# A change to a kernel

A Trainium2 kernel in Tile. Each change is traced through the code before it is run; then its result is given, and at the end why.

## The reference

~~~python
import numpy as np
import jax
import jax.numpy as jnp
def _softmax(x, axis=-1):
    return jax.nn.softmax(x, axis=axis)
def _gelu(x):
    return jax.nn.gelu(x, approximate=True)
def _silu(x):
    return jax.nn.silu(x)
def _sigmoid(x):
    return jax.nn.sigmoid(x)
def _layernorm(x, axis=-1, eps=1e-05):
    m = jnp.mean(x, axis=axis, keepdims=True)
    v = jnp.var(x, axis=axis, keepdims=True)
    return (x - m) / jnp.sqrt(v + eps)
def _scatter_add(tgt, idx, src, axis=0):
    return tgt.at[idx].add(src)
def _segment_sum(src, seg, n):
    return jax.ops.segment_sum(src, seg, n)
kernel_name = 'mk_gnn_resnorm_d1_gnn_r8_304728'
def setup_inputs(seed: int=0):
    np.random.seed(seed)
    _w = jnp.asarray
    def _rec_inputs():
        import jax
        import jax.numpy as jnp
        _gk = jax.random.key(seed)
        x = -0.000202 + 1 * jax.random.normal(jax.random.fold_in(_gk, 1), (12500, 64), jnp.float32)
        src = jax.random.randint(jax.random.fold_in(_gk, 2), (400000,), 0, 12500, jnp.int32)
        dst = jax.random.randint(jax.random.fold_in(_gk, 3), (400000,), 0, 12500, jnp.int32)
        _o = jnp.argsort(dst, stable=True)
        src = src[_o]
        dst = dst[_o]
        edge_attr_16 = 0.000196303 + 1.00016 * jax.random.normal(jax.random.fold_in(_gk, 11), (400000, 16), jnp.float32)
        return (x, src, dst, edge_attr_16)
    x, src, dst, edge_attr_16 = _rec_inputs()
    def _L0_gnn_setup():
        import jax, jax.numpy as jnp
        import numpy as np
        N_NODES = 12500
        N_EDGES = 200000
        HIDDEN = 64
        EDGE_DIM = 16
        key = jax.random.key(seed)
        ks = jax.random.split(key, 9)
        x = jax.random.normal(ks[0], (N_NODES, HIDDEN), dtype=jnp.float32)
        edge_index = jax.random.randint(ks[1], (2, N_EDGES), 0, N_NODES, dtype=jnp.int32)
        edge_attr = jax.random.normal(ks[2], (N_EDGES, EDGE_DIM), dtype=jnp.float32)
        s1 = 1.0 / np.sqrt(HIDDEN * 2 + EDGE_DIM)
        s2 = 1.0 / np.sqrt(HIDDEN)
        s3 = 1.0 / np.sqrt(HIDDEN * 2)
        W1 = jax.random.uniform(ks[3], (HIDDEN * 2 + EDGE_DIM, HIDDEN), jnp.float32, -s1, s1)
        b1 = jax.random.uniform(ks[4], (HIDDEN,), jnp.float32, -s1, s1)
        W2 = jax.random.uniform(ks[5], (HIDDEN, HIDDEN), jnp.float32, -s2, s2)
        b2 = jax.random.uniform(ks[6], (HIDDEN,), jnp.float32, -s2, s2)
        W3 = jax.random.uniform(ks[7], (HIDDEN * 2, HIDDEN), jnp.float32, -s3, s3)
        b3 = jax.random.uniform(ks[8], (HIDDEN,), jnp.float32, -s3, s3)
        return {'x': x, 'edge_index': edge_index, 'edge_attr': edge_attr, 'W1': W1, 'b1': b1, 'W2': W2, 'b2': b2, 'W3': W3, 'b3': b3}
    _L0_gnn_all = _L0_gnn_setup()
    _L0_gnn_in = {k: v for k, v in _L0_gnn_all.items() if k in ('W1', 'b1', 'W2', 'b2', 'W3', 'b3')}
    del _L0_gnn_all
    return {'x': x, 'src': src, 'dst': dst, 'edge_attr_16': edge_attr_16, 'L0_gnn_W1': _L0_gnn_in['W1'], 'L0_gnn_b1': _L0_gnn_in['b1'], 'L0_gnn_W2': _L0_gnn_in['W2'], 'L0_gnn_b2': _L0_gnn_in['b2'], 'L0_gnn_W3': _L0_gnn_in['W3'], 'L0_gnn_b3': _L0_gnn_in['b3']}
def reference(x, src, dst, edge_attr_16, L0_gnn_W1, L0_gnn_b1, L0_gnn_W2, L0_gnn_b2, L0_gnn_W3, L0_gnn_b3):
    import jax
    import jax.numpy as jnp
    def _L0_gnn_ref(x, edge_index, edge_attr, W1, b1, W2, b2, W3, b3):
        import jax, jax.numpy as jnp
        import numpy as np
        N_NODES = 12500
        N_EDGES = 200000
        HIDDEN = 64
        EDGE_DIM = 16
        src, dst = (edge_index[0], edge_index[1])
        m_in = jnp.concatenate([x[src], x[dst], edge_attr], axis=-1)
        h = jax.nn.silu(m_in @ W1 + b1)
        messages = jax.nn.silu(h @ W2 + b2)
        agg = jax.ops.segment_sum(messages, dst, num_segments=x.shape[0])
        node_in = jnp.concatenate([x, agg], axis=-1)
        return jax.nn.silu(node_in @ W3 + b3)
    edge_index = jnp.stack([src, dst])
    x = _layernorm(x + _L0_gnn_ref(x, edge_index, edge_attr_16, L0_gnn_W1, L0_gnn_b1, L0_gnn_W2, L0_gnn_b2, L0_gnn_W3, L0_gnn_b3), axis=-1)
    return x
_drawn_inputs = setup_inputs
def setup_inputs(seed=0):
    import zlib
    import numpy as np
    out = dict(_drawn_inputs(seed))
    spreads = {}
    factors = {}
    for name, (base, spread) in spreads.items():
        noise = np.random.default_rng([zlib.crc32(name.encode()), seed]).standard_normal(out[name].shape)
        drawn = base * np.exp(spread * noise) if base else spread * noise
        out[name] = jnp.asarray(drawn.astype(out[name].dtype))
    for name, factor in factors.items():
        out[name] = (out[name] * factor).astype(out[name].dtype)
    return out
~~~

## The kernel

This version passes the check below.

~~~python
from contextlib import ExitStack
import concourse.bass as bass
import concourse.tile as tile
from concourse import mybir
from concourse.bass import ds
from concourse.masks import make_identity
from concourse._compat import with_exitstack
F32 = mybir.dt.float32
I32 = mybir.dt.int32
AF = mybir.ActivationFunctionType
OP = mybir.AluOpType
AX = mybir.AxisListType
PSUM = bass.MemoryType.PSUM
DRAM = bass.MemoryType.DRAM
ENG = mybir.EngineType
P = 128
G = 4
CT = 24
OT = 8
W = 112
AHEAD = 3
RAW = 12
TABLES = 4
LAG = CT * P // 32
U = 125
NACC = 4
GAHEAD = 2
@with_exitstack
def kernel_body(
    ctx: ExitStack,
    tc: tile.TileContext,
    x: bass.AP,
    xt: bass.AP,
    src_c: bass.AP,
    dst_c: bass.AP,
    dst_row: bass.AP,
    attr_t: bass.AP,
    base: bass.AP,
    w1: bass.AP,
    b1: bass.AP,
    w2: bass.AP,
    b2: bass.AP,
    w3: bass.AP,
    b3: bass.AP,
    out: bass.AP,
    edges: int,
):
    nc = tc.nc
    N, D = x.shape
    const = ctx.enter_context(tc.tile_pool(name="const", bufs=1))
    dram = ctx.enter_context(tc.tile_pool(name="dram", bufs=1, space=DRAM))
    pa = dram.tile([N, D], F32, name="pa")
    badi = const.tile([1, 1], I32, name="badi")
    ident = const.tile([P, P], F32, name="ident")
    make_identity(nc, ident)
    with ExitStack() as inner:
        windows(inner, tc, ident, badi, pa, x, xt, src_c, dst_c, dst_row, attr_t, base, w1, b1, w2, b2, w3, b3, out, edges)
    flag = nc.values_load(badi[0:1, 0:1], min_val=0, max_val=2 * P,
                          skip_runtime_bounds_check_because="a count of partitions")
    with tc.If(flag > 0):
        general(tc, ident, x, xt, src_c, dst_c, dst_row, attr_t, w1, b1, w2, b2, w3, b3, out, edges)
def windows(ctx, tc, ident, badi, pa, x, xt, src_c, dst_c, dst_row, attr_t, base, w1, b1, w2, b2, w3, b3, out, edges):
    nc = tc.nc
    N, D = x.shape
    NP = xt.shape[1]
    A = attr_t.shape[0]
    TILES = edges // P
    NCH = base.shape[1]
    assert W + A == P and N + W <= NP
    const = ctx.enter_context(tc.tile_pool(name="fconst", bufs=1))
    fast = ctx.enter_context(tc.tile_pool(name="fast", bufs=1))
    sc = fast.tile([P, TILES], I32, name="sc")
    nc.sync.dma_start(sc[:, :CT], src_c[:, :CT])
    bi = fast.tile([1, NCH], I32, name="bi")
    nc.sync.dma_start(bi, base)
    dc = fast.tile([P, TILES], I32, name="dc")
    nc.sync.dma_start(dc[:, :CT], dst_c[:, :CT])
    w1ab = const.tile([D, 2, D], F32, name="w1ab")
    nc.sync.dma_start(w1ab, w1[0:2 * D, :].rearrange("(s k) m -> k s m", k=D))
    w1d = const.tile([P, P], F32, name="w1d")
    nc.vector.memset(w1d, 0.0)
    b1s = const.tile([P, 1], F32, name="b1s")
    w2d = const.tile([P, P], F32, name="w2d")
    nc.vector.memset(w2d, 0.0)
    w3s = const.tile([P, D], F32, name="w3s")
    for s in range(2):
        h = slice(s * D, (s + 1) * D)
        nc.scalar.dma_start(w1d[h, h], w1[0:D, :])
        nc.scalar.dma_start(b1s[h, :], b1.rearrange("(k o) -> k o", o=1))
        nc.scalar.dma_start(w2d[h, h], w2)
        nc.scalar.dma_start(w3s[h, :], w3[D:2 * D, :])
    w3x = const.tile([D + 1, D], F32, name="w3x")
    nc.scalar.dma_start(w3x[0:D, :], w3[0:D, :])
    nc.scalar.dma_start(w3x[D:D + 1, :], b3.rearrange("(o k) -> o k", o=1))
    b2r = const.tile([1, OT, D], F32, name="b2r")
    nc.scalar.dma_start(b2r, b2.rearrange("(o i k) -> o i k", o=1, i=1).to_broadcast([1, OT, D]))
    ones = const.tile([1, P], F32, name="ones")
    nc.vector.memset(ones, 1.0)
    onec = const.tile([P, 1], F32, name="onec")
    nc.vector.memset(onec, 1.0)
    zero = const.tile([P, 1], F32, name="zero")
    nc.vector.memset(zero, 0.0)
    pre = ctx.enter_context(tc.tile_pool(name="pre", bufs=2))
    mis = ctx.enter_context(tc.tile_pool(name="mis", bufs=2, space=PSUM))
    XC = 2048
    xqs = {}
    def table(c):
        n = min(4 * P, N - c)
        if c % XC == 0:
            xqs[0] = pre.tile([D, XC], F32, name="xq")
            w = min(XC, NP - c)
            nc.sync.dma_start(xqs[0][:, :w], xt[:, c:c + w])
        ps = mis.tile([P, 4, D], F32, name="mm")
        k = (n + P - 1) // P
        for i in range(k):
            o = c % XC + i * P
            nc.tensor.matmul(ps[:, i, :], xqs[0][:, o:o + P], w1ab[:, 0, :], start=True, stop=True)
        t = pre.tile([P, 4, D], F32, name="t")
        nc.vector.tensor_copy(t[:, :k], ps[:, :k])
        f = n // P
        if f:
            nc.scalar.dma_start(pa[c:c + f * P, :].rearrange("(i p) d -> p i d", p=P), t[:, :f])
        if n % P:
            nc.scalar.dma_start(pa[c + f * P:c + n, :], t[:n % P, f, :])
    agg = fast.tile([P, NP], F32, name="agg")
    bf = fast.tile([1, NCH], F32, name="bf")
    nc.vector.tensor_copy(bf, bi)
    rowi = fast.tile([P, W], I32, name="rowi")
    nc.gpsimd.iota(rowi, pattern=[[1, W]], base=0, channel_multiplier=0)
    row = fast.tile([P, W], F32, name="row")
    nc.vector.tensor_copy(row, rowi)
    coli = fast.tile([P, 1], I32, name="coli")
    nc.gpsimd.iota(coli, pattern=[[0, 1]], base=0, channel_multiplier=1)
    colf = fast.tile([P, 1], F32, name="colf")
    nc.vector.tensor_copy(colf, coli)
    wb = fast.tile([P, NCH], F32, name="wb")
    wps = ctx.enter_context(tc.tile_pool(name="wps", bufs=1, space=PSUM))
    wrow = wps.tile([P, 512], F32, name="wrow")
    wn = wrow[:, 3 * W:3 * W + NCH]
    assert 3 * W + NCH <= 512
    pb = mis.tile([P, NCH], F32, name="mm")
    nc.tensor.matmul(pb, ones, bf, start=True, stop=True)
    nc.vector.tensor_copy(wb, pb)
    nc.vector.tensor_scalar(wn, pb, colf, None, op0=OP.add)
    xw = []
    for k in range(3):
        t = fast.tile([P, D], F32, name=f"xw{k}")
        nc.sync.dma_start(t[W:P, :], w1[2 * D:2 * D + A, :])
        xw.append(t)
    octs = []
    for c in range(NCH):
        t1 = min(TILES, (c + 1) * CT)
        octs += [(c, t, min(OT, t1 - t), t == c * CT, t + OT >= t1) for t in range(c * CT, t1, OT)]
    with tc.tile_pool(name="gat", bufs=AHEAD + 2) as gat, tc.tile_pool(name="hot", bufs=3) as hot, \
            tc.tile_pool(name="work", bufs=2) as work, tc.tile_pool(name="win", bufs=2) as win, \
            tc.tile_pool(name="ps1", bufs=2, space=PSUM) as ps1, \
            tc.tile_pool(name="ps2", bufs=2, space=PSUM) as ps2, \
            tc.tile_pool(name="psa", bufs=1, space=PSUM) as psa, \
            tc.tile_pool(name="nx", bufs=2) as nx, tc.tile_pool(name="nv", bufs=1) as nv:
        got, loaded, made = {}, {}, {}
        winrow, winreg = {}, {}
        sums = psa.tile([P, 2, W], F32, name="pg")
        def gather(o):
            c, t0, n, first, last = octs[o]
            ga = gat.tile([P, OT, D], F32, name="ga")
            if n % 2:
                nc.vector.memset(ga[:, n, :], 0.0)
            for i in range(n):
                nc.gpsimd.indirect_dma_start(
                    out=ga[:, i, :], out_offset=None, in_=x if o < RAW else pa[:, :],
                    in_offset=bass.IndirectOffsetOnAxis(ap=sc[:, t0 + i:t0 + i + 1], axis=0))
            got[o] = ga
        def window(c):
            regs = nc.values_load(bi[0:1, c:c + 1], engines=(ENG.SP, ENG.DVE), min_val=0, max_val=N - 1,
                                  skip_runtime_bounds_check_because="dst names a node")
            winreg[c] = regs
            xr = win.tile([D, W], F32, name="xr")
            nc.sync.dma_start(xr, xt[:, ds(regs, W)])
            pw = mis.tile([P, D], F32, name="mm")
            nc.tensor.matmul(pw[0:W, :], xr, w1ab[:, 1, :], start=True, stop=True)
            nc.vector.tensor_copy(xw[c % 3][0:W, :], pw[0:W, :])
            r = wrow[:, c % 3 * W:(c % 3 + 1) * W]
            nc.vector.tensor_scalar(r, row, wb[:, c:c + 1], None, op0=OP.add)
            winrow[c] = r
        def load(o):
            c, t0, n, first, last = octs[o]
            n2 = n + n % 2
            e = slice(t0 * P, (t0 + n2) * P)
            dr = hot.tile([W, OT * P], I32, name="dr")
            nc.sync.dma_start(dr[:, :n2 * P], dst_row[:, e].to_broadcast([W, n2 * P]))
            oh = hot.tile([P, OT * P], F32, name="oh")
            nc.sync.dma_start(oh[W:P, :n2 * P], attr_t[:, e])
            loaded[o] = dr, oh
        def first_layer(o):
            c, t0, n, first, last = octs[o]
            n2 = n + n % 2
            k = n2 // 2
            ga = got.pop(o)
            dr, oh = loaded.pop(o)
            nc.vector.tensor_tensor(oh[0:W, :n2 * P], dr[:, :n2 * P], wn[0:W, c:c + 1].to_broadcast([W, n2 * P]),
                                    op=OP.is_equal)
            eh = hot.tile([P, OT, W], F32, name="eh")
            nc.vector.tensor_tensor(eh[:, :n], winrow[c][:, None, :].to_broadcast([P, n, W]),
                                    dc[:, t0:t0 + n, None].to_broadcast([P, n, W]), op=OP.is_equal)
            p1 = ps1.tile([P, OT // 2, P], F32, name="p1")
            ohv = oh.rearrange("p (i s e) -> p s i e", s=2, e=P)
            for s in range(2):
                nc.tensor.matmul(p1[s * D:(s + 1) * D, :k], xw[c % 3], ohv[:, s, :k], start=True, stop=False,
                                 skip_group_check=True)
            if o < RAW:
                pt = mis.tile([P, OT // 2, P], F32, name="mm")
                for i in range(k):
                    nc.tensor.matmul(pt[:, i, :], ga[:, 2 * i:2 * i + 2, :].rearrange("p s d -> p (s d)"), ident,
                                     start=True, stop=True)
                xg = work.tile([P, OT // 2, P], F32, name="xg")
                nc.vector.tensor_copy(xg[:, :k], pt[:, :k])
                nc.tensor.matmul(p1[:, :k], w1d, xg[:, :k], start=False, stop=True, skip_group_check=True)
            for i in range(k if o >= RAW else 0):
                nc.tensor.matmul(p1[:, i, :], ga[:, 2 * i:2 * i + 2, :].rearrange("p s d -> p (s d)"), ident,
                                 start=False, stop=(i == k - 1), skip_group_check=True)
            h = work.tile([P, OT // 2, P], F32, name="h")
            nc.scalar.activation(h[:, :k], p1[:, :k], AF.Silu, bias=b1s)
            made[o] = h, eh
        def second_layer(o):
            c, t0, n, first, last = octs[o]
            n2 = n + n % 2
            k = n2 // 2
            h, eh = made.pop(o)
            p2 = ps2.tile([P, OT, D], F32, name="p2")
            nc.tensor.matmul(p2[:, :n2, :], ones, b2r[:, :n2, :], start=True, stop=False, skip_group_check=True)
            for i in range(k):
                nc.tensor.matmul(p2[:, 2 * i:2 * i + 2, :].rearrange("p s d -> p (s d)"), h[:, i, :], w2d,
                                 start=False, stop=(i == k - 1), skip_group_check=True)
            m = work.tile([P, OT, D], F32, name="m")
            nc.scalar.activation(m[:, :n2], p2[:, :n2], AF.Silu)
            made[o] = m, eh
        def add_up(o):
            c, t0, n, first, last = octs[o]
            m, eh = made.pop(o)
            pg = sums[:, c % 2, :]
            for i in range(n):
                s = i % 2
                nc.tensor.matmul(pg[s * D:(s + 1) * D, :], m[:, i, :], eh[:, i, :],
                                 start=(first and i < 2), stop=(last and i >= n - 2), skip_group_check=True)
            if last:
                a = agg[:, ds(winreg[c], W)]
                nc.vector.tensor_tensor(a, a, pg, op=OP.add)
        groups = [(c, min(G * P, N - c)) for c in range(0, N, G * P)]
        NG = len(groups)
        v = nv.tile([P, NG, G, D], F32, name="v")
        mv = nv.tile([P, NG * G, 2], F32, name="mv")
        rstd = nv.tile([P, NG * G], F32, name="rstd")
        eps = nv.tile([P, 1], F32, name="eps")
        xo = [nv.tile([D + 1, G * P], F32, name=f"xo{k}") for k in range(2)]
        def node(q):
            c, n = groups[q]
            p = n // G
            assert p * G == n
            xa = nx.tile([P, G, D], F32, name="xa")
            nc.sync.dma_start(xa[:p], x[c:c + n, :].rearrange("(p i) d -> p i d", i=G))
            xc = xo[q % 2]
            nc.sync.dma_start(xc[0:D, :n], xt[:, c:c + n])
            po = mis.tile([P, G, D], F32, name="mm")
            av = agg[:, c:c + n].rearrange("k (p i) -> k i p", i=G)
            xv = xc[:, :n].rearrange("k (p i) -> k i p", i=G)
            for i in range(G):
                nc.tensor.matmul(po[:p, i, :], xv[:, i], w3x, start=True, stop=False)
                nc.tensor.matmul(po[:p, i, :], av[:, i], w3s, start=False, stop=True)
            z = nx.tile([P, G, D], F32, name="z")
            nc.scalar.activation(z[:p], po[:p], AF.Silu)
            nc.vector.tensor_add(v[:p, q], xa[:p], z[:p])
            st = nx.tile([P, G, 6], F32, name="st")
            for i in range(G):
                nc.vector.bn_stats(st[:p, i, :], v[:p, q, i, :])
                nc.vector.bn_aggr(mv[:p, q * G + i, :], st[:p, i, :])
        def roots(q0, q1):
            r = rstd[:, q0 * G:q1 * G]
            nc.scalar.activation(r, mv[:, q0 * G:q1 * G, 1], AF.Sqrt, bias=eps)
            nc.vector.reciprocal(r, r)
        def store(q):
            c, n = groups[q]
            p = n // G
            for i in range(G):
                j = q * G + i
                nc.vector.tensor_scalar(v[:p, q, i, :], v[:p, q, i, :], mv[:p, j, 0:1], rstd[:p, j:j + 1],
                                        op0=OP.subtract, op1=OP.mult)
            nc.sync.dma_start(out[c:c + n, :].rearrange("(p i) d -> p i d", i=G), v[:p, q])
        STEP = CT * P * N // edges
        due = [-(-(c + n + LAG) // STEP) for c, n in groups]
        RB = 6
        todo = {}
        for q in range(NG):
            if due[q] < NCH:
                todo.setdefault(due[q], []).append(lambda q=q: node(q))
                if q % RB == RB - 1:
                    todo[due[q]].append(lambda q=q: roots(q - RB + 1, q + 1))
                    for r in range(RB):
                        at = min(due[q] + 1 + r // 2, NCH - 1)
                        todo.setdefault(at, []).append(lambda g=q - RB + 1 + r: store(g))
        early = sum(d < NCH for d in due)
        rest = early - early % RB
        NO = len(octs)
        for o in range(min(AHEAD, NO)):
            gather(o)
        window(0)
        load(0)
        load(1)
        tables = list(range(0, N, 4 * P))
        per = -(-len(tables) // TABLES)
        for o in range(NO):
            for c in tables[o * per:(o + 1) * per]:
                table(c)
            if o == 0:
                nc.sync.dma_start(sc[:, CT:], src_c[:, CT:])
                nc.sync.dma_start(dc[:, CT:], dst_c[:, CT:])
            if o == 0:
                for k in range(0, NP, 2048):
                    n = min(2048, NP - k)
                    nc.scalar.activation(agg[:, k:k + n], zero.to_broadcast([P, n]), AF.Copy)
            if o == RAW:
                nc.vector.memset(mv, 1.0)
                nc.vector.memset(eps, 1e-5)
                for t in xo:
                    nc.vector.memset(t[D:D + 1, :], 1.0)
            if o + AHEAD < NO:
                gather(o + AHEAD)
            if o + 2 < NO:
                load(o + 2)
            if o + 2 < NO and octs[o + 2][3]:
                window(octs[o + 2][0])
            first_layer(o)
            if o:
                add_up(o - 1)
            if octs[o][3]:
                for f in todo.get(octs[o][0], []):
                    f()
            second_layer(o)
        off = nv.tile([P, TILES], F32, name="off")
        full = (TILES // CT) * CT
        nc.vector.tensor_tensor(off[:, :full].rearrange("p (c t) -> p c t", t=CT),
                                dc[:, :full].rearrange("p (c t) -> p c t", t=CT),
                                wb[:, :full // CT, None].to_broadcast([P, full // CT, CT]), op=OP.subtract)
        if full < TILES:
            nc.vector.tensor_scalar(off[:, full:], dc[:, full:], wb[:, NCH - 1:NCH], None, op0=OP.subtract)
        evi = nv.tile([P, NCH], I32, name="evi")
        nc.gpsimd.iota(evi, pattern=[[STEP, NCH]], base=0, channel_multiplier=0)
        lag = nv.tile([P, NCH], F32, name="lag")
        nc.vector.tensor_tensor(lag, evi, wb, op=OP.subtract)
        lim = nv.tile([P, 3], F32, name="lim")
        nc.vector.tensor_reduce(lim[:, 0:1], off, AX.X, OP.min)
        nc.vector.tensor_reduce(lim[:, 1:2], off, AX.X, OP.max)
        nc.vector.tensor_reduce(lim[:, 2:3], lag, AX.X, OP.max)
        bad = nv.tile([P, 3], F32, name="bad")
        nc.vector.tensor_scalar(bad[:, 0:1], lim[:, 0:1], 0.0, None, op0=OP.is_lt)
        nc.vector.tensor_scalar(bad[:, 1:2], lim[:, 1:2], float(W - 1), None, op0=OP.is_gt)
        nc.vector.tensor_scalar(bad[:, 2:3], lim[:, 2:3], float(LAG), None, op0=OP.is_gt)
        pc = mis.tile([1, 3], F32, name="mm")
        nc.tensor.matmul(pc, onec, bad, start=True, stop=True)
        bs = nv.tile([1, 1], F32, name="bs")
        nc.vector.tensor_reduce(bs, pc, AX.X, OP.add)
        nc.vector.tensor_copy(badi, bs)
        add_up(NO - 1)
        for q in range(early, NG):
            node(q)
        roots(rest, NG)
        for q in range(rest, NG):
            store(q)
@with_exitstack
def general(ctx, tc, ident, x, xt, src_c, dst_c, dst_row, attr_t, w1, b1, w2, b2, w3, b3, out, edges):
    nc = tc.nc
    N, D = x.shape
    A = attr_t.shape[0]
    turns = edges // (U * P)
    assert turns * U * P == edges
    ROWS = N + P
    dram = ctx.enter_context(tc.tile_pool(name="gdram", bufs=1, space=DRAM))
    const = ctx.enter_context(tc.tile_pool(name="gconst", bufs=1))
    pa = dram.tile([N, D], F32, name="gpa")
    pb = dram.tile([N, D], F32, name="gpb")
    accs = [dram.tile([ROWS, D], F32, name=f"acc{k}") for k in range(NACC)]
    w1ab = const.tile([D, 2, D], F32, name="gw1ab")
    nc.sync.dma_start(w1ab, w1[0:2 * D, :].rearrange("(s k) m -> k s m", k=D))
    w1c = const.tile([A, D], F32, name="w1c")
    nc.sync.dma_start(w1c, w1[2 * D:2 * D + A, :])
    b1c = const.tile([D, 1], F32, name="b1c")
    nc.sync.dma_start(b1c, b1.rearrange("(k o) -> k o", o=1))
    w2b = const.tile([D + 1, D], F32, name="w2b")
    nc.sync.dma_start(w2b[0:D, :], w2)
    nc.sync.dma_start(w2b[D:D + 1, :], b2.rearrange("(o k) -> o k", o=1))
    w3x = const.tile([D, D], F32, name="gw3x")
    nc.sync.dma_start(w3x, w3[0:D, :])
    w3b = const.tile([D + 1, D], F32, name="w3b")
    nc.sync.dma_start(w3b[0:D, :], w3[D:2 * D, :])
    nc.sync.dma_start(w3b[D:D + 1, :], b3.rearrange("(o k) -> o k", o=1))
    before = const.tile([P, P], F32, name="before")
    col = const.tile([P, P], I32, name="col")
    nc.gpsimd.iota(col, pattern=[[1, P]], base=0, channel_multiplier=-1)
    nc.vector.tensor_scalar(before, col, 0.0, None, op0=OP.is_lt)
    spare = const.tile([P, 1], F32, name="spare")
    sparei = const.tile([P, 1], I32, name="sparei")
    nc.gpsimd.iota(sparei, pattern=[[0, 1]], base=N, channel_multiplier=1)
    nc.vector.tensor_copy(spare, sparei)
    ht = []
    for k in range(3):
        h = const.tile([D + 1, G * P], F32, name=f"ht{k}")
        nc.vector.memset(h[D:D + 1, :], 1.0)
        ht.append(h)
    node_groups = [(c, min(G * P, N - c)) for c in range(0, N, G * P)]
    def tiles(c, n):
        return [(i, min(P, n - i * P)) for i in range((n + P - 1) // P)]
    with tc.tile_pool(name="gpre", bufs=3) as pre, tc.tile_pool(name="zero", bufs=1) as zp, \
            tc.tile_pool(name="gpre_ps", bufs=4, space=PSUM) as pps:
        width = ROWS * D // P
        assert width * P == ROWS * D
        zero = zp.tile([P, width], F32, name="zero")
        nc.gpsimd.memset(zero, 0.0)
        for a in accs:
            nc.scalar.dma_start(bass.AP(tensor=a.tensor, offset=a.offset, ap=[[width, P], [1, width]]), zero)
        for c, n in node_groups:
            xc = pre.tile([D, G * P], F32, name="gxc")
            nc.sync.dma_start(xc[:, :n], xt[:, c:c + n])
            ps = pps.tile([P, G, 2 * D], F32, name="gps")
            t = pre.tile([P, G, 2 * D], F32, name="gt")
            for i, p in tiles(c, n):
                nc.tensor.matmul(ps[:p, i, :], xc[:, i * P:i * P + p], w1ab.rearrange("k s m -> k (s m)"),
                                 start=True, stop=True)
                nc.vector.tensor_copy(t[:p, i], ps[:p, i])
                r = slice(c + i * P, c + i * P + p)
                nc.sync.dma_start(pa[r, :], t[:p, i, :D])
                nc.sync.dma_start(pb[r, :], t[:p, i, D:])
    groups = [(t, min(G, U - t)) for t in range(0, U, G)]
    with tc.tile_pool(name="turn", bufs=1) as turn, tc.tile_pool(name="ggat", bufs=GAHEAD + 2) as gat, \
            tc.tile_pool(name="gwork", bufs=2) as work, tc.tile_pool(name="sums", bufs=3) as sums, \
            tc.tile_pool(name="gps1", bufs=2, space=PSUM) as ps1, \
            tc.tile_pool(name="gps2", bufs=2, space=PSUM) as ps2, \
            tc.tile_pool(name="gps3", bufs=2, space=PSUM) as ps3:
        with tc.For_i(0, turns, 1) as it:
            si = turn.tile([P, U], I32, name="si")
            nc.sync.dma_start(si, src_c[:, ds(it * U, U)])
            di = turn.tile([P, U], I32, name="di")
            nc.sync.dma_start(di, dst_c[:, ds(it * U, U)])
            df = turn.tile([P, U], F32, name="df")
            nc.vector.tensor_copy(df, di)
            off = turn.tile([P, U], F32, name="goff")
            nc.vector.tensor_scalar(off, df, spare, -1.0, op0=OP.subtract, op1=OP.mult)
            got, done = {}, {}
            def gather(g):
                t0, n = groups[g]
                ga = gat.tile([P, G, D], F32, name="gga")
                gb = gat.tile([P, G, D], F32, name="gb")
                for i in range(n):
                    for o, table, ix in ((ga, pa, si), (gb, pb, di)):
                        nc.gpsimd.indirect_dma_start(
                            out=o[:, i, :], out_offset=None, in_=table[:, :],
                            in_offset=bass.IndirectOffsetOnAxis(ap=ix[:, t0 + i:t0 + i + 1], axis=0))
                at = gat.tile([A, G * P], F32, name="at")
                e = it * (U * P) + t0 * P
                nc.sync.dma_start(at[:, :n * P], attr_t[:, ds(e, n * P)])
                dr = gat.tile([P, G * P], I32, name="gdr")
                nc.sync.dma_start(dr[:, :n * P], dst_row[:, ds(e, n * P)].to_broadcast([P, n * P]))
                got[g] = ga, gb, at, dr
            def compute(g):
                t0, n = groups[g]
                ga, gb, at, dr = got.pop(g)
                w = n * P
                same = work.tile([P, G, P], F32, name="same")
                nc.vector.tensor_tensor(same[:, :n], dr.rearrange("p (g e) -> p g e", g=G)[:, :n],
                                        df[:, t0:t0 + n, None].to_broadcast([P, n, P]), op=OP.is_equal)
                earlier = work.tile([P, G, P], F32, name="earlier")
                nc.vector.tensor_tensor(earlier[:, :n], same[:, :n],
                                        before[:, None, :].to_broadcast([P, n, P]), op=OP.mult)
                cnt = work.tile([P, G], F32, name="cnt")
                nc.vector.tensor_reduce(cnt[:, :n], earlier[:, :n], AX.X, OP.add)
                move = work.tile([P, G], F32, name="move")
                nc.vector.scalar_tensor_tensor(move[:, :n], cnt[:, :n], 0.0, off[:, t0:t0 + n],
                                               op0=OP.is_gt, op1=OP.mult)
                ix = sums.tile([P, G], I32, name="ix")
                nc.vector.tensor_tensor(ix[:, :n], move[:, :n], df[:, t0:t0 + n], op=OP.add)
                p1 = ps1.tile([D, G * P], F32, name="gp1")
                nc.tensor.matmul(p1[:, :w], w1c, at[:, :w], start=True, stop=False, skip_group_check=True)
                for i in range(n):
                    c = slice(i * P, (i + 1) * P)
                    nc.tensor.matmul(p1[:, c], ga[:, i, :], ident, start=False, stop=False, skip_group_check=True)
                    nc.tensor.matmul(p1[:, c], gb[:, i, :], ident, start=False, stop=(i == n - 1),
                                     skip_group_check=True)
                h = ht[g % len(ht)]
                nc.scalar.activation(h[0:D, :w], p1[:, :w], AF.Silu, bias=b1c)
                p2 = ps2.tile([P, G, D], F32, name="gp2")
                for i in range(n):
                    nc.tensor.matmul(p2[:, i, :], h[:, i * P:(i + 1) * P], w2b, start=True, stop=True)
                m = work.tile([P, G, D], F32, name="gm")
                nc.scalar.activation(m[:, :n], p2[:, :n], AF.Silu)
                p3 = ps3.tile([P, G, D], F32, name="p3")
                for i in range(n):
                    nc.tensor.matmul(p3[:, i, :], same[:, i, :], m[:, i, :], start=True, stop=True)
                s = sums.tile([P, G, D], F32, name="s")
                nc.scalar.copy(s[:, :n], p3[:, :n])
                done[g] = s, ix
            def scatter(g):
                t0, n = groups[g]
                s, ix = done.pop(g)
                for i in range(n):
                    nc.gpsimd.indirect_dma_start(
                        out=accs[(t0 + i) % NACC][:, :],
                        out_offset=bass.IndirectOffsetOnAxis(ap=ix[:, i:i + 1], axis=0),
                        in_=s[:, i, :], in_offset=None, compute_op=OP.add)
            for g in range(min(GAHEAD, len(groups))):
                gather(g)
            for g in range(len(groups)):
                if g + GAHEAD < len(groups):
                    gather(g + GAHEAD)
                compute(g)
                if g:
                    scatter(g - 1)
            scatter(len(groups) - 1)
    with tc.tile_pool(name="ld", bufs=3) as ld, tc.tile_pool(name="nw", bufs=3) as nw, \
            tc.tile_pool(name="np1", bufs=3, space=PSUM) as np1, \
            tc.tile_pool(name="np2", bufs=3, space=PSUM) as np2:
        NG = len(node_groups)
        v = const.tile([P, NG, G, D], F32, name="gv")
        mv = const.tile([P, NG * G, 2], F32, name="gmv")
        nc.vector.memset(mv, 1.0)
        for k, (c, n) in enumerate(node_groups):
            xc = ld.tile([D, G * P], F32, name="gxn")
            nc.sync.dma_start(xc[:, :n], xt[:, c:c + n])
            pt = np1.tile([D, G * P], F32, name="pt")
            po = np2.tile([P, G, D], F32, name="gpo")
            h = ht[k % len(ht)]
            for i, p in tiles(c, n):
                r = slice(c + i * P, c + i * P + p)
                parts = []
                for q in range(NACC):
                    a = ld.tile([P, D], F32, name=f"a{q}")
                    nc.sync.dma_start(a[:p], accs[q][r, :])
                    parts.append(a)
                for q in range(1, NACC):
                    nc.vector.tensor_add(parts[0][:p], parts[0][:p], parts[q][:p])
                e = slice(i * P, i * P + p)
                nc.tensor.transpose(pt[:, e], parts[0][:p, :], ident[:p, :p])
                nc.scalar.copy(h[0:D, e], pt[:, e])
                nc.tensor.matmul(po[:p, i, :], xc[:, e], w3x, start=True, stop=False)
                nc.tensor.matmul(po[:p, i, :], h[:, e], w3b, start=False, stop=True)
                z = nw.tile([P, D], F32, name="gz")
                nc.scalar.activation(z[:p], po[:p, i], AF.Silu)
                nc.scalar.dma_start(v[:p, k, i, :], x[r, :])
                nc.vector.tensor_add(v[:p, k, i, :], v[:p, k, i, :], z[:p])
                st = nw.tile([P, 6], F32, name="gst")
                nc.vector.bn_stats(st[:p], v[:p, k, i, :])
                nc.vector.bn_aggr(mv[:p, k * G + i, :], st[:p])
        rstd = const.tile([P, NG * G], F32, name="grstd")
        eps = const.tile([P, 1], F32, name="geps")
        nc.vector.memset(eps, 1e-5)
        nc.scalar.activation(rstd, mv[:, :, 1], AF.Sqrt, bias=eps)
        nc.vector.reciprocal(rstd, rstd)
        for k, (c, n) in enumerate(node_groups):
            for i, p in tiles(c, n):
                j = k * G + i
                nc.vector.tensor_scalar(v[:p, k, i, :], v[:p, k, i, :], mv[:p, j, 0:1], rstd[:p, j:j + 1],
                                        op0=OP.subtract, op1=OP.mult)
                nc.sync.dma_start(out[c + i * P:c + i * P + p, :], v[:p, k, i, :])
def kernel(x, src, dst, edge_attr_16, L0_gnn_W1, L0_gnn_b1, L0_gnn_W2, L0_gnn_b2, L0_gnn_W3, L0_gnn_b3):
    import numpy as np
    import concourse.bacc as bacc
    from concourse.bass_utils import run_bass_kernel_spmd
    x = np.ascontiguousarray(x)
    n, d = x.shape
    e, a = edge_attr_16.shape
    tiles = e // P
    assert tiles * P == e
    pad = (tiles % 2) * P
    dst = np.asarray(dst)
    arrays = {
        "x": x,
        "xt": np.concatenate([x, np.zeros((P, d), x.dtype)]).T,
        "src_c": np.asarray(src).reshape(tiles, P).T,
        "dst_c": dst.reshape(tiles, P).T,
        "dst_row": np.concatenate([dst, np.full(pad, -1, dst.dtype)])[None],
        "attr_t": np.concatenate([np.asarray(edge_attr_16), np.zeros((pad, a), x.dtype)]).T,
        "base": dst[::CT * P][None],
        "w1": L0_gnn_W1, "b1": L0_gnn_b1, "w2": L0_gnn_W2, "b2": L0_gnn_b2, "w3": L0_gnn_W3, "b3": L0_gnn_b3,
    }
    arrays = {f"in_{k}": np.ascontiguousarray(v) for k, v in arrays.items()}
    nc = bacc.Bacc("TRN2", target_bir_lowering=False, num_devices=1)
    args = [nc.dram_tensor(k, v.shape, mybir.dt.from_np(v.dtype), kind="ExternalInput").ap() for k, v in arrays.items()]
    args.append(nc.dram_tensor("out_0", (n, d), F32, kind="ExternalOutput").ap())
    with tile.TileContext(nc) as tc:
        kernel_body(tc, *args, e)
    r = run_bass_kernel_spmd(nc, [arrays], core_ids=[0])
    return r.results[0]["out_0"]
~~~

## The check

Each version is built for the chip and then run in the instruction-level simulator with its race detector on. The run must end, and the outputs must be finite and agree with the reference within bounds. A version can fail by a data race, a semaphore race, a deadlock, NaN or inf, wrong values, a read of memory that it has not written, or a refusal by the build. The simulator fills memory that was never written with NaN and refuses most reads of bytes that still belong to an earlier tile. Tile gives a tile its slot at its first write; tiles of one tag take their slots in the order in which the code first writes them, while other ready work may be reordered; a deadlock over slots is found when the kernel is built. The race detector takes semaphore waits and drains, with what follows from them, as order. Queue order serves between TensorE's matmuls and transposes, except in the row-tile case below; on another engine it does not order a compute instruction's write after an earlier compute instruction's read, whatever the distance. It also counts as data races, when nothing orders them, two engines on one PSUM bank and 32-partition quadrant, reads included; two matmuls from different row tiles of one tiling mode into one bank and quadrant; and two Pool instructions in which different Q7 cores both read or both write the same 16 partitions, the cores being counted from each operand's start partition. A wait on an engine's compute instruction covers its earlier compute instructions. Most reads of SBUF or PSUM bytes last written under another tensor's name are refused, padding included.

## Change 1, to the kernel above

~~~diff
--- before.py
+++ after.py
@@ -6,6 +6,7 @@
 from concourse.masks import make_identity
 from concourse._compat import with_exitstack
 F32 = mybir.dt.float32
+BF16 = mybir.dt.bfloat16
 I32 = mybir.dt.int32
 AF = mybir.ActivationFunctionType
 OP = mybir.AluOpType
@@ -19,7 +20,7 @@
 OT = 8
 W = 112
 AHEAD = 3
-RAW = 12
+RAW = 14
 TABLES = 4
 LAG = CT * P // 32
 U = 125
@@ -92,8 +93,19 @@
     w3x = const.tile([D + 1, D], F32, name="w3x")
     nc.scalar.dma_start(w3x[0:D, :], w3[0:D, :])
     nc.scalar.dma_start(w3x[D:D + 1, :], b3.rearrange("(o k) -> o k", o=1))
-    b2r = const.tile([1, OT, D], F32, name="b2r")
-    nc.scalar.dma_start(b2r, b2.rearrange("(o i k) -> o i k", o=1, i=1).to_broadcast([1, OT, D]))
+    left = const.tile([1, D], F32, name="left")
+    nc.scalar.dma_start(left, b2.rearrange("(o k) -> o k", o=1))
+    b2p = const.tile([3, D], BF16, name="b2p")
+    for s in range(3):
+        part = const.tile([1, D], BF16, name=f"part{s}")
+        nc.vector.tensor_copy(part, left)
+        if s < 2:
+            nc.vector.tensor_tensor(left, left, part, op=OP.subtract)
+        nc.scalar.dma_start(b2p[s:s + 1, :], part)
+    b2r = const.tile([3, OT, D], BF16, name="b2r")
+    nc.vector.tensor_copy(b2r, b2p[:, None, :].to_broadcast([3, OT, D]))
+    one3 = const.tile([3, P], BF16, name="one3")
+    nc.vector.memset(one3, 1.0)
     ones = const.tile([1, P], F32, name="ones")
     nc.vector.memset(ones, 1.0)
     onec = const.tile([P, 1], F32, name="onec")
@@ -152,6 +164,7 @@
         t1 = min(TILES, (c + 1) * CT)
         octs += [(c, t, min(OT, t1 - t), t == c * CT, t + OT >= t1) for t in range(c * CT, t1, OT)]
     with tc.tile_pool(name="gat", bufs=AHEAD + 2) as gat, tc.tile_pool(name="hot", bufs=3) as hot, \
+            tc.tile_pool(name="ehp", bufs=4) as ehp, \
             tc.tile_pool(name="work", bufs=2) as work, tc.tile_pool(name="win", bufs=2) as win, \
             tc.tile_pool(name="ps1", bufs=2, space=PSUM) as ps1, \
             tc.tile_pool(name="ps2", bufs=2, space=PSUM) as ps2, \
@@ -199,7 +212,7 @@
             dr, oh = loaded.pop(o)
             nc.vector.tensor_tensor(oh[0:W, :n2 * P], dr[:, :n2 * P], wn[0:W, c:c + 1].to_broadcast([W, n2 * P]),
                                     op=OP.is_equal)
-            eh = hot.tile([P, OT, W], F32, name="eh")
+            eh = ehp.tile([P, OT, W], F32, name="eh")
             nc.vector.tensor_tensor(eh[:, :n], winrow[c][:, None, :].to_broadcast([P, n, W]),
                                     dc[:, t0:t0 + n, None].to_broadcast([P, n, W]), op=OP.is_equal)
             p1 = ps1.tile([P, OT // 2, P], F32, name="p1")
@@ -212,7 +225,7 @@
                 for i in range(k):
                     nc.tensor.matmul(pt[:, i, :], ga[:, 2 * i:2 * i + 2, :].rearrange("p s d -> p (s d)"), ident,
                                      start=True, stop=True)
-                xg = work.tile([P, OT // 2, P], F32, name="xg")
+                xg = work.tile([P, OT // 2, P], F32, name="m")
                 nc.vector.tensor_copy(xg[:, :k], pt[:, :k])
                 nc.tensor.matmul(p1[:, :k], w1d, xg[:, :k], start=False, stop=True, skip_group_check=True)
             for i in range(k if o >= RAW else 0):
@@ -227,7 +240,7 @@
             k = n2 // 2
             h, eh = made.pop(o)
             p2 = ps2.tile([P, OT, D], F32, name="p2")
-            nc.tensor.matmul(p2[:, :n2, :], ones, b2r[:, :n2, :], start=True, stop=False, skip_group_check=True)
+            nc.tensor.matmul(p2[:, :n2, :], one3, b2r[:, :n2, :], start=True, stop=False, skip_group_check=True)
             for i in range(k):
                 nc.tensor.matmul(p2[:, 2 * i:2 * i + 2, :].rearrange("p s d -> p (s d)"), h[:, i, :], w2d,
                                  start=False, stop=(i == k - 1), skip_group_check=True)
@@ -326,15 +339,16 @@
                 gather(o + AHEAD)
             if o + 2 < NO:
                 load(o + 2)
+            first_layer(o)
             if o + 2 < NO and octs[o + 2][3]:
                 window(octs[o + 2][0])
-            first_layer(o)
-            if o:
-                add_up(o - 1)
-            if octs[o][3]:
-                for f in todo.get(octs[o][0], []):
+            if o >= 2:
+                add_up(o - 2)
+            if o >= 1 and octs[o - 1][3]:
+                for f in todo.get(octs[o - 1][0], []):
                     f()
-            second_layer(o)
+            if o >= 1:
+                second_layer(o - 1)
         off = nv.tile([P, TILES], F32, name="off")
         full = (TILES // CT) * CT
         nc.vector.tensor_tensor(off[:, :full].rearrange("p (c t) -> p c t", t=CT),
@@ -359,6 +373,8 @@
         bs = nv.tile([1, 1], F32, name="bs")
         nc.vector.tensor_reduce(bs, pc, AX.X, OP.add)
         nc.vector.tensor_copy(badi, bs)
+        add_up(NO - 2)
+        second_layer(NO - 1)
         add_up(NO - 1)
         for q in range(early, NG):
             node(q)
~~~

### Trace

1. Hunks in order.
- `BF16` is added.
- `RAW` goes from 12 to 14: gather source (`x` or `pa`), the `xg` path, and the `o == RAW` memsets.
- `b2r` becomes bf16 [3, 8, 64], built from `left`, `part0..2`, `b2p`; `one3` is new.
- New SBUF pool `ehp`, bufs=4.
- `eh` moves from `hot` (3 slots) to `ehp`.
- `xg` takes name "m" and shares the 2 slots of tag "m" in `work`.
- The first matmul into `p2` uses `one3` and bf16 `b2r`.
- Loop order becomes first_layer(o), window, add_up(o-2), todo of o-1, second_layer(o-1).
- The tail gains add_up(NO-2) and second_layer(NO-1).

2. Sizes. TILES = 3125, NCH = 131 (130 × 24 = 3120, 5 left), NO = 391. Octet 390 is chunk 130 with n = 5, n2 = 6, first and last. STEP = 96, LAG = 96.

3. Bias split. `left` is written by DMA, then `tensor_copy(part, left)` and `left - part` on VectorE, all on partition 0, so both inputs start in one quadrant. Each `part{s}` has its own name and slot. The DMA `b2p[s:s + 1, :] <- part` is bf16 to bf16, so it needs no cast and is legal on the ACT queue. All three rows of `b2p` are written before the broadcast copy into `b2r`. Three bf16 parts carry about 24 bits, so their sum equals b2 to fp32 precision.

4. The matmul `p2[:, :n2, :], one3, b2r`: K = 3 rows, M = 128, up to 512 fp32 columns, one bank. Output is fp32 PSUM, so the accumulation is fp32. `start=True` covers all four quadrants and columns 0..n2·64; the fp32 matmuls with `start=False` add onto exactly those columns. Is it a row-tile conflict? Its operands start at partition 0, as do `h` and `w2d`, and the Trainium skill, TensorE: Matmul & The Clock Gate, takes the row tile from the operands' start partition: row 0 for both. Whether the builder checks dtype changes inside one group is not printed.

5. The `made` dictionary. second_layer(j) runs at o = j+1 and pops (h, eh) stored at o = j. add_up(j) runs at o = j+2 and pops (m, eh) stored at o = j+1. After o = 390, second_layer has covered 0..389 and add_up 0..388. The tail runs add_up(389), second_layer(390), add_up(390): every octet once.

6. Tag "m", 2 slots: can the shared tag deadlock? Both tiles are 2048 bytes per partition. First-write order: o=0: xg0. o=1: xg1, m0. o=2: xg2, [add_up(0)], m1. o=3: xg3, [add_up(1)], m2.
- xg0 takes A, freed by the `w1d` matmul. xg1 takes B, freed likewise. m0 takes A.
- xg2 takes B and frees it. m1 takes B. add_up(0) frees A.
- xg3 needs one slot: m0's is free once add_up(0) is done, and add_up(0) needs only m0, eh0 and `sums`. xg3 takes A and frees it.
- m2 takes A; m1 holds B until add_up(1).
- xg4 needs m1's release: add_up(1) needs m1, eh1 and add_up(0), nothing from first_layer(4).
In code order, at first_layer(o) only m(o-2) is live, and at second_layer(o-1) add_up(o-2) is already written. At most two tiles are live, with a slot drawn from the free pool. If slots instead rotated strictly, xg3 would follow xg2's slot and m2 would follow m1's, whose reader add_up(1) precedes second_layer(2); xg2 follows xg1 and m1 follows m0. That also resolves. From o = 14 only m remains. No cycle.

7. Other slots. `eh`: at first_layer(o), eh(o-2), eh(o-1), eh(o) are live, 3 of 4. `h`: h(o-1) and h(o), 2 of 2; h(o) needs h(o-2), read by second_layer(o-2) at o-1. `dr`/`oh`: load(o+2) has o, o+1, o+2 live, 3 of 3. `p1`, `p2` and "mm" tiles are each consumed inside the function that writes them.

8. Window buffers, 3 deep. window(c) runs at o = 3c-2, the middle octet of chunk c-1, now after first_layer(o). It overwrites `xw[c % 3]` and the `wrow` section of chunk c-3, last read by first_layer(3c-7). add_up reads `eh`, not `winrow`. The first reader is first_layer(3c); window(130) at o = 388 precedes first_layer(390). `wrow` is accessed by VectorE only.

9. `sums` halves share one bank: does a `start=True` of chunk c+1 clear an open group of chunk c? The Trainium skill, PSUM — Partial Sum Buffer, says such a matmul clears the bits of the whole bank on its quadrants. add_up calls still come in octet order, each adding into `sums`, so chunk c's last matmul precedes chunk c+1's first; only bits are cleared, and the VectorE add into `agg` reads data that remain. `sums` is one tile, so Tile orders that read against the TensorE writes to the bank. In octet 390, i = 0 and 1 both start, on partitions 0-63 and 64-127.

10. Is `agg` complete when node(q) reads it? todo[d] now runs at o = 3d+1, directly after add_up(3d-1), the last octet of chunk d-1, which issues the add into `agg`. Before the change it ran at o = 3d after add_up(3d-1). The same chunks are summed. Chunk d has base ≥ 96d − LAG ≥ c+n when the lag flag is clear, so it does not touch those nodes.

11. Is any todo dropped? The last octet checked is octs[389], and only first octets trigger: chunks 0..129. todo[130] would need o = 391, which does not exist, and the tail does not call it. Is todo[130] empty? due[q] = ceil((512(q+1)+96)/96): q=17 gives 97, q=22 gives 124, q=23 gives 12384/96 = 129, q=24 gives ceil(12596/96) = 132. So early = 24 and rest = 24. For q = 23, q % 6 == 5: roots(18, 24) goes to todo[129], and the stores go to `at = min(129 + 1 + r // 2, 130)` = 130 for all six r. todo[130] therefore holds store(18..23).

12. Following it. Before the change o = 390 was a first octet and ran todo[130]. Now no call reaches it. The tail runs `node(24)`, `roots(24, 25)` and `store(q) for q in range(rest, NG)`, which is store(24) only. Rows 18 × 512 = 9216 to 12287 of `out` get no DMA from `windows`.

13. Does `general` rewrite them? Only if flag > 0. A chunk of 3072 edges spans about 96 nodes with a spread near 2, under W − 1 = 111. The drift of base from 96c has a spread of at most about sqrt(400000)/2/32 ≈ 10 nodes, far under 96. The flag is 0, and the rows stay unwritten, filled with NaN by the simulator.

14. `RAW` = 14. Tables: 25, per = 7, written at o = 0..3. gather(14), the first from `pa`, is issued at o = 11. The memsets at o = 14 precede node(0): due[0] = 7, run at o = 22.

15. Space. `ehp` adds 3584 bytes, dropping tag "xg" returns 4096, and the constants change by under 1.5 KiB. PSUM pools are unchanged.

16. Weighing. Slots, banks and ordering close, and a build refusal of the bf16 matmul rests on nothing printed. The dropped todo[130] is certain on every schedule: no kernel instruction reads the missing rows, the run should end, and `out` rows 9216..12287 should come back as NaN. The forecast is a non-finite output.

Verdict before the run: it produces NaN or inf (chance of passing: 3 in 100).

### Result

The version produced NaN or inf.

~~~text
output 0 (12500, 64): relative error nan (under 2e-2 is asked for); farthest at (9216, 0): nan for -0.3961646258831024; 196608 of 800000 elements are not finite
~~~

## Trying a fix

Steps 11 and 12 found this fault: `todo[130]`, holding store(18) to store(23), is never called. Six groups of 512 rows start at row 9216, the message's farthest row, and 3072 × 64 = 196608 is its non-finite count. The tail must run that entry.

~~~diff
--- before.py
+++ after.py
@@ -375,4 +375,7 @@
         nc.vector.tensor_copy(badi, bs)
         add_up(NO - 2)
+        if octs[NO - 1][3]:
+            for f in todo.get(octs[NO - 1][0], []):
+                f()
         second_layer(NO - 1)
         add_up(NO - 1)
~~~

Octet 390 is a first octet, so the tail now runs `todo[130]` once, in the loop body's order. Its six stores read `v`, `mv` and `rstd`, completed by `roots(18, 24)` at o = 388. They need no new tile, slot or bank. The condition prevents a repeat if the last chunk had several octets. The remaining risk is a wrong value that the NaN result hid; the count of non-finite elements leaves every other row finite. Chance of passing: 93 in 100.

The patched version passed the check.

The patched version passed: the non-finite elements are gone and no wrong value had hidden behind them; it was not run on a chip. The patch cures the fault. It only restores the missing calls, and the bf16 bias, the shared tag "m" and the later `second_layer` all stay. Running the loop to o = NO with guarded calls would mend it too. `RAW` = 14 and the `ehp` pool were not tested alone.

## Why change 1 failed

The deciding rule comes from the code: each `todo` key needs a call, and a call keyed on `octs[o - 1]` inside `for o in range(NO)` never sees the last octet. In the kernel before the change, `if octs[o][3]:` fired at o = 390, since chunk 130's only octet is also its first. A chip would be harmed too, since the code never writes those rows (not run).

The trace in hindsight. Step 11 decided it, by computing due[23] = 129 and the clamp to 130, and step 12 named the rows. Step 4 left open an unprinted builder check on the bf16 matmul inside an fp32 group; the build accepted it. Step 13 rested on a statistical estimate that the flag is 0; the unwritten rows confirm that `general` did not run. Step 6's shared tag "m" did not deadlock, and the patched version keeps it.

To carry over. When a pipeline stage is shifted to o - 1 or o - 2 in a static loop, list every call keyed on the shifted index, deferred `todo` lists included, and check that the tail makes the last ones. Compute what a clamp such as `min(..., NCH - 1)` piles onto the last key.
